# A change to a kernel

A Trainium2 kernel in Tile for eight cores. Each change is traced through the code before it is run; then its result is given, and at the end why.

## The inputs

From the reference program:

~~~python
kernel_name = 'mk_xattn_seq_d1_seqx_r2_14386f'
~~~

The reference program's inputs, by name, type and shape, before any split over the cores:

~~~text
x: bfloat16 [16, 256, 512]
ctx_512: bfloat16 [16, 256, 256]
fside_BxSxS_0: bfloat16 [16, 256, 256]
L0_xattn_a_ln1_g: bfloat16 [512]
L0_xattn_a_ln1_b: bfloat16 [512]
L0_xattn_a_ln2_g: bfloat16 [256]
L0_xattn_a_ln2_b: bfloat16 [256]
L0_xattn_a_Wq: bfloat16 [512, 512]
L0_xattn_a_bq: bfloat16 [512]
L0_xattn_a_Wk: bfloat16 [256, 512]
L0_xattn_a_bk: bfloat16 [512]
L0_xattn_a_Wv: bfloat16 [256, 512]
L0_xattn_a_bv: bfloat16 [512]
L0_xattn_a_Wo: bfloat16 [512, 512]
L0_xattn_a_bo: bfloat16 [512]
L0_xattn_v_ln1_g: bfloat16 [512]
L0_xattn_v_ln1_b: bfloat16 [512]
L0_xattn_v_ln2_g: bfloat16 [256]
L0_xattn_v_ln2_b: bfloat16 [256]
L0_xattn_v_Wq: bfloat16 [512, 512]
L0_xattn_v_bq: bfloat16 [512]
L0_xattn_v_Wk: bfloat16 [256, 512]
L0_xattn_v_bk: bfloat16 [512]
L0_xattn_v_Wv: bfloat16 [256, 512]
L0_xattn_v_bv: bfloat16 [512]
L0_xattn_v_Wo: bfloat16 [512, 512]
L0_xattn_v_bo: bfloat16 [512]
L0_xattn_ln_g: bfloat16 [512]
L0_xattn_ln_b: bfloat16 [512]
L0_xattn_fc_W: bfloat16 [512, 512]
L0_xattn_fc_b: bfloat16 [512]
~~~

## The kernel

This version passes the check below.

~~~python
from concourse import mybir
from concourse.libnrt import PhysicalAddress, get_dma_mask_from_physical, logical_to_physical_core_id
from concourse.masks import make_identity
F32 = mybir.dt.float32
BF = mybir.dt.bfloat16
ALU = mybir.AluOpType
ACTF = mybir.ActivationFunctionType
AX = mybir.AxisListType
ENG = mybir.EngineType
GROUPS = [list(range(8))]
EPS = 1e-5
SCALE = 512 ** -0.5
P = 128
QUART = ("core_a", "core_b")
ALL = ("core_a", "core_b", "hbm")
ARMS = 128
def input_shard_spec():
    spec = {
        "x": (ALL, None, None),
        "ctx_512": (ALL, None, None),
        "fside_BxSxS_0": (ALL, None, None),
    }
    for m in "av":
        n = f"L0_xattn_{m}_"
        spec[n + "Wq"] = (QUART, None)
        spec[n + "ln1_g"] = (QUART,)
        spec[n + "ln1_b"] = (QUART,)
        spec[n + "Wk"] = ("hbm", None)
        spec[n + "Wv"] = ("hbm", None)
        spec[n + "ln2_g"] = ("hbm",)
        spec[n + "ln2_b"] = ("hbm",)
        spec[n + "Wo"] = (None, QUART)
        spec[n + "bo"] = (QUART,)
    return spec
def route_to_rank0(arm):
    rank = arm.logical % 8
    phys0 = logical_to_physical_core_id(arm.logical - rank, arm.node_id_4, trn_type="TRN2")
    pa = PhysicalAddress.from_phys(phys0)
    return rank, pa, get_dma_mask_from_physical(arm.pa.phys, phys0)
ORDER = """
W Twq0 Twk0 eq0 Twq1 ek0 Twk1 eq1 A0 xs0 ek1 xs1 A1 vA_t Twv0 vA_e xr0 pe u ev0 xn0 Twv1 ue
B0 ev1 xn1 pw zs00 Tx0 Tx1 xe0 B1 pwe xe1 vB_t zs01 sendA vB_e zr0 pBe y zn00 zn01 Tz00 ye
ze00 Tz01 ze01 pc_ pce sendB rg t00 tA00 tD00 t01 vF_t vF_e xs2 xs3 fr fcs tA01 tD01 xr1
zs10 S0 fre S1 mx0 mx1 ex0 ccr xn2 cr ex1 pn0 Tx2 xn3 T0 cre zs11 Tx3 xe2 Oi0 pn1 xe3 Te0
zr1 T1 zn10 zn11 C0 Te1 Ce0 t10 tA10 tD10 O0 C1 Ce1 t11 tA11 tD11 os0 Oi1 or0 O1 on0 Tz10
os1 Tz11 ze10 or1 ze11 S2 V0 on1 S3 Ve0 mx2 V1 F0 Ve1 R0 mx3 ex2 F1 R1 pn2 ex3 T2 Te2 Oi2 C2
pn3 Ce2 T3 Te3 O2 C3 os2 Ce3 or2 Oi3 O3 on2 os3 V2 Ve2 or3 F2 on3 V3 R2 Ve3 F3 R3
""".split()
def kernel(tc, ins, outs):
    nc = tc.nc
    out = outs[0]
    PE, ACT, DVE, POOL = nc.tensor, nc.scalar, nc.vector, nc.gpsimd
    w = lambda m, n: ins[f"L0_xattn_{'av'[m]}_{n}"]
    with (
        tc.sbuf_pool(name="const", bufs=1) as cp,
        tc.sbuf_pool(name="work", bufs=4) as wk,
        tc.psum_pool(name="tp", bufs=2) as ptp,
        tc.psum_pool(name="po", bufs=3) as ppo,
        tc.psum_pool(name="pc", bufs=1) as ppc,
        tc.psum_pool(name="sc", bufs=2) as psc,
    ):
        nc.scalar.preload_act_table_set("natural_log_exp_and_others")
        allA = cp.tile([P, 8, 262], BF, name="allA")
        allB = cp.tile([P, 8, 258], BF, name="allB")
        payA = cp.tile([P, 262], BF, name="payA")
        payB = cp.tile([P, 258], BF, name="payB")
        recv = [cp.tile([P, 7, 512], BF, name=f"recv{t}") for t in range(4)]
        wq = [cp.tile([P, 512], BF, name=f"wq{m}") for m in range(2)]
        wkk = [cp.tile([P, 512], BF, name=f"wk{m}") for m in range(2)]
        wv = [cp.tile([P, 512], BF, name=f"wv{m}") for m in range(2)]
        wo = [cp.tile([P, 4, P], BF, name=f"wo{m}") for m in range(2)]
        fcw = cp.tile([P, 4, 512], BF, name="fcw")
        xt = [cp.tile([P, 512], BF, name=f"xt{t}") for t in range(4)]
        zt = [[cp.tile([P, 2, 256], BF, name=f"zt{b}{m}") for m in range(2)] for b in range(2)]
        xf = ins["x"].rearrange("b (t p) d -> p (b t) d", p=P)
        zf = [ins[n].rearrange("b (t p) d -> p (b t) d", p=P) for n in ("ctx_512", "fside_BxSxS_0")]
        fcv = ins["L0_xattn_fc_W"].rearrange("(c p) n -> p c n", p=P)
        def load_z(b):
            for m in range(2):
                nc.sync.dma_start(zt[b][m][:], zf[m][:, 2 * b:2 * b + 2, :])
        def load_x(b):
            for t in (2 * b, 2 * b + 1):
                nc.sync.dma_start(xt[t][:], xf[:, t, :])
        for m in range(2):
            nc.sync.dma_start(wq[m][:], w(m, "Wq")[:, :])
            nc.scalar.dma_start(wkk[m][:], w(m, "Wk")[:, :])
        load_x(0)
        load_z(0)
        for m in range(2):
            nc.sync.dma_start(wv[m][:], w(m, "Wv")[:, :])
            nc.sync.dma_start(wo[m][:], w(m, "Wo").rearrange("(c p) n -> p c n", p=P))
        load_x(1)
        load_z(1)
        for h in range(2):
            nc.sync.dma_start(fcw[:, 2 * h:2 * h + 2, :], fcv[:, 2 * h:2 * h + 2, :])
        ident = cp.tile([P, P], BF, name="ident")
        make_identity(nc, ident[:])
        warm = cp.tile([P, 512], BF, name="warm")
        DVE.memset(warm[:], 0.0)
        eps = cp.tile([P, 1], F32, name="eps")
        DVE.memset(eps[:], EPS)
        ones = cp.tile([1, P], BF, name="ones")
        DVE.memset(ones[:], 1.0)
        vec, span, col, colb = {}, {}, {}, {}
        groups = {
            "A": [(f"{nm}{m}", w(m, key), rows) for nm, key, rows in
                  (("bq", "bq", 4), ("b1", "ln1_b", 1), ("g1", "ln1_g", 1)) for m in range(2)],
            "B": [(f"{nm}{m}", w(m, key), rows) for nm, key, rows in
                  (("b2", "ln2_b", 1), ("bv", "bv", 4), ("bo", "bo", 1)) for m in range(2)],
            "F": [("lng", ins["L0_xattn_ln_g"], 4), ("lnb", ins["L0_xattn_ln_b"], 4)],
        }
        for tag, items in groups.items():
            v = vec[tag] = cp.tile([16, P], BF, name="vec" + tag)
            n = 0
            span[tag] = []
            for nm, src, rows in items:
                POOL.dma_start(v[n:n + rows, :], src[:].rearrange("(c p) -> c p", p=P))
                span[tag].append((nm, n, rows))
                n += rows
            if tag == "A":
                for m in range(2):
                    POOL.dma_start(payA[:, 260 + m:261 + m], w(m, "ln2_g")[:].unsqueeze(1))
        fcb = cp.tile([1, 512], BF, name="fcb")
        POOL.dma_start(fcb[:], ins["L0_xattn_fc_b"][:].unsqueeze(0))
        T = {}
        step = {}
        def stage(name):
            def keep(f):
                step[name] = f
            return keep
        def evac(eng, dst, src):
            if eng is ACT:
                eng.copy(dst, src)
            else:
                eng.tensor_copy(dst, src)
        def transposes(key, blocks):
            pt = T[key] = ptp.tile([P, 512], BF, name="ptp")
            for c, blk in enumerate(blocks):
                PE.transpose(pt[:, c * P:(c + 1) * P], blk, ident[:])
        blocks = lambda t: [t[:, c * P:(c + 1) * P] for c in range(4)]
        flat = lambda t: t[:].rearrange("p a b -> p (a b)")
        @stage("W")
        def _():
            pw = psc.tile([P, 2, 256], F32, name="psc")
            for _ in range(7):
                PE.matmul(pw[:].rearrange("p a b -> p (a b)"), warm[:, 0:P], warm[:], start=True, stop=True)
        wqT = [cp.tile([P, 512], BF, name=f"wqT{m}") for m in range(2)]
        wkT = [cp.tile([P, 512], BF, name=f"wkT{m}") for m in range(2)]
        wvT = [cp.tile([P, 512], BF, name=f"wvT{m}") for m in range(2)]
        xT = [cp.tile([P, 4, 256], BF, name=f"xT{b}") for b in range(2)]
        zn = [[cp.tile([P, 2, 256], BF, name=f"zn{b}{m}") for m in range(2)] for b in range(2)]
        zT = [[cp.tile([P, 2, 256], BF, name=f"zT{b}{m}") for m in range(2)] for b in range(2)]
        tT = [[cp.tile([P, 2, 256], BF, name=f"tT{b}{m}") for m in range(2)] for b in range(2)]
        for m in range(2):
            step[f"Twq{m}"] = lambda m=m: transposes(f"wq{m}", blocks(wq[m]))
            step[f"eq{m}"] = lambda m=m: ACT.copy(wqT[m][:], T[f"wq{m}"][:])
            step[f"Twk{m}"] = lambda m=m: transposes(f"wk{m}", blocks(wkk[m]))
            step[f"ek{m}"] = lambda m=m: DVE.tensor_copy(wkT[m][:], T[f"wk{m}"][:])
            step[f"Twv{m}"] = lambda m=m: transposes(f"wv{m}", blocks(wv[m]))
            step[f"ev{m}"] = lambda m=m: ACT.copy(wvT[m][:], T[f"wv{m}"][:])
        def vec_transpose(tag):
            n = span[tag][-1][1] + span[tag][-1][2]
            T["v" + tag] = ptp.tile([P, 512], BF, name="ptp")
            PE.transpose(T["v" + tag][:, :n], vec[tag][:n, :], ident[:n, :n])
        def vec_evac(tag):
            n = span[tag][-1][1] + span[tag][-1][2]
            vc = cp.tile([P, n], F32, name="vc" + tag)
            vcb = cp.tile([P, n], BF, name="vcb" + tag)
            DVE.tensor_copy(vc[:], T["v" + tag][:, :n])
            DVE.tensor_copy(vcb[:], T["v" + tag][:, :n])
            for nm, r, rows in span[tag]:
                col[nm], colb[nm] = vc[:, r:r + rows], vcb[:, r:r + rows]
        for tag in "ABF":
            step[f"v{tag}_t"] = lambda tag=tag: vec_transpose(tag)
            step[f"v{tag}_e"] = lambda tag=tag: vec_evac(tag)
        def project(key, wt, nm):
            pu = T[key] = ppc.tile([P, 512], F32, name="pc")
            for m in range(2):
                for c in range(4):
                    PE.matmul(pu[:, m * 4 + c:m * 4 + c + 1], wt[m][:, c * P:(c + 1) * P],
                              colb[f"{nm}{m}"], start=True, stop=True)
        def project_evac(key, nm, scale):
            u = T[key + "s"] = cp.tile([P, 8], BF, name=key + "s")
            for m in range(2):
                DVE.scalar_tensor_tensor(u[:, m * 4:m * 4 + 4], col[f"{nm}{m}"], scale,
                                         T[key][:, m * 4:m * 4 + 4], op0=ALU.mult, op1=ALU.add)
        def fold_a(m):
            if m == 0:
                T["pA"] = ppo.tile([P, 512], F32, name="po")
            for c in range(4):
                PE.matmul(T["pA"][:, m * P:(m + 1) * P], wqT[m][:, c * P:(c + 1) * P],
                          wkT[m][:, c * P:(c + 1) * P], start=c == 0, stop=c == 3)
        step["A0"], step["A1"] = lambda: fold_a(0), lambda: fold_a(1)
        step["u"] = lambda: project("u", wq, "b1")
        step["ue"] = lambda: project_evac("u", "bq", 0.25)
        @stage("pw")
        def _():
            for m in range(2):
                for c in range(4):
                    PE.matmul(T["u"][:, 8 + m:9 + m], wkT[m][:, c * P:(c + 1) * P],
                              T["us"][:, m * 4 + c:m * 4 + c + 1], start=c == 0, stop=c == 3)
        @stage("pe")
        def _():
            for m in range(2):
                DVE.tensor_scalar(payA[:, m * P:(m + 1) * P], T["pA"][:, m * P:(m + 1) * P],
                                  col[f"g1{m}"], None, op0=ALU.mult)
        @stage("pwe")
        def _():
            DVE.tensor_copy(payA[:, 256:258], T["u"][:, 8:10])
            DVE.tensor_sub(payA[:, 258:260], T["u"][:, 8:10], payA[:, 256:258])
        step["y"] = lambda: project("y", wv, "b2")
        step["ye"] = lambda: project_evac("y", "bv", 0.5)
        def fold_b(m):
            if m == 0:
                T["pB"] = ppo.tile([P, 512], F32, name="po")
            for c in range(4):
                PE.matmul(T["pB"][:, m * P:(m + 1) * P], wvT[m][:, c * P:(c + 1) * P],
                          wo[m][:, c, :], start=c == 0, stop=c == 3)
        step["B0"], step["B1"] = lambda: fold_b(0), lambda: fold_b(1)
        @stage("pc_")
        def _():
            for m in range(2):
                for c in range(4):
                    PE.matmul(T["y"][:, 8:9], wo[m][:, c, :], T["ys"][:, m * 4 + c:m * 4 + c + 1],
                              start=m + c == 0, stop=m + c == 4)
        @stage("pBe")
        def _():
            g2c = cp.tile([P, 2], F32, name="g2c")
            DVE.tensor_copy(g2c[:], payA[:, 260:262])
            for m in range(2):
                DVE.tensor_scalar(payB[:, m * P:(m + 1) * P], T["pB"][:, m * P:(m + 1) * P],
                                  g2c[:, m:m + 1], None, op0=ALU.mult)
        @stage("pce")
        def _():
            bo2 = cp.tile([P, 1], F32, name="bo2")
            DVE.tensor_add(bo2[:], col["bo0"], col["bo1"])
            ccl = cp.tile([P, 1], F32, name="ccl")
            DVE.scalar_tensor_tensor(ccl[:], bo2[:], 0.5, T["y"][:, 8:9], op0=ALU.mult, op1=ALU.add)
            DVE.tensor_copy(payB[:, 256:257], ccl[:])
            DVE.tensor_sub(payB[:, 257:258], ccl[:], payB[:, 256:257])
        def stats(src, mv):
            st = wk.tile([P, 6], F32, name="st", bufs=8)
            DVE.bn_stats(st[:], src)
            DVE.bn_aggr(mv, st[:])
        def rstd(dst, var):
            ACT.activation(dst, var, ACTF.Ln, bias=eps[:])
            ACT.activation(dst, dst, ACTF.Exp, scale=-0.5)
        def normalise(eng, dst, src, mv, rs):
            eng.tensor_scalar(dst, src, mv[:, 0:1], rs, op0=ALU.subtract, op1=ALU.mult)
        mvx = [cp.tile([P, 2, 2], F32, name=f"mvx{b}") for b in range(2)]
        rsx = [cp.tile([P, 2], F32, name=f"rsx{b}") for b in range(2)]
        mvz = [cp.tile([P, 4, 2], F32, name=f"mvz{b}") for b in range(2)]
        rsz = [cp.tile([P, 4], F32, name=f"rsz{b}") for b in range(2)]
        def x_norm(t):
            b, k = divmod(t, 2)
            xh = T[f"xh{t}"] = wk.tile([P, 512], BF, name="xh")
            normalise(DVE, xh[:], xt[t][:], mvx[b][:, k, :], rsx[b][:, k:k + 1])
        for t in range(4):
            b, k = divmod(t, 2)
            step[f"xs{t}"] = lambda t=t, b=b, k=k: stats(xt[t][:], mvx[b][:, k, :])
            step[f"xn{t}"] = lambda t=t: x_norm(t)
            step[f"Tx{t}"] = lambda t=t: transposes(f"x{t}", blocks(T[f"xh{t}"]))
            step[f"xe{t}"] = lambda t=t, b=b, k=k: ACT.copy(
                xT[b][:, :, k * P:(k + 1) * P], T[f"x{t}"][:].rearrange("p (c q) -> p c q", c=4))
        def z_stats(b, m):
            for k in range(2):
                stats(zt[b][m][:, k, :], mvz[b][:, 2 * m + k, :])
        def z_norm(b, m):
            for k in range(2):
                i = 2 * m + k
                normalise(DVE if b == 0 else POOL, zn[b][m][:, k, :], zt[b][m][:, k, :],
                          mvz[b][:, i, :], rsz[b][:, i:i + 1])
        for b in range(2):
            step[f"xr{b}"] = lambda b=b: rstd(rsx[b][:], mvx[b][:, :, 1])
            step[f"zr{b}"] = lambda b=b: rstd(rsz[b][:], mvz[b][:, :, 1])
            for m in range(2):
                step[f"zs{b}{m}"] = lambda b=b, m=m: z_stats(b, m)
                step[f"zn{b}{m}"] = lambda b=b, m=m: z_norm(b, m)
                step[f"Tz{b}{m}"] = lambda b=b, m=m: transposes(
                    f"z{b}{m}", [zn[b][m][:, k, d * P:(d + 1) * P] for d in range(2) for k in range(2)])
                step[f"ze{b}{m}"] = lambda b=b, m=m: ACT.copy(flat(zT[b][m]), T[f"z{b}{m}"][:])
        rg = cp.tile([P, 2, 2], F32, name="rg")
        g2f = cp.tile([P, 2, 2], F32, name="g2f")
        @stage("rg")
        def _():
            hl = cp.tile([P, 2, 4], F32, name="hl")
            DVE.tensor_reduce(
                hl[:], allA[:, :, 256:260].rearrange("p (i j) m -> p j m i", j=2), axis=AX.X, op=ALU.add)
            DVE.tensor_copy(g2f[:], allA[:, 0:2, 260:262])
            DVE.tensor_add(rg[:], hl[:, :, 0:2], hl[:, :, 2:4])
            DVE.tensor_mul(rg[:], rg[:], g2f[:])
        def t_mm(b, m):
            pt = T[f"t{b}{m}"] = ppo.tile([P, 512], F32, name="po")
            for j in range(2):
                for c in range(4):
                    PE.matmul(pt[:, j * 256:(j + 1) * 256], allA[:, 2 * c + j, m * P:(m + 1) * P],
                              xT[b][:, c, :], start=c == 0, stop=c == 3)
        for b in range(2):
            for m in range(2):
                step[f"t{b}{m}"] = lambda b=b, m=m: t_mm(b, m)
                step[f"tA{b}{m}"] = lambda b=b, m=m: ACT.activation(
                    tT[b][m][:, 0, :], T[f"t{b}{m}"][:, 0:256], ACTF.Identity,
                    bias=rg[:, 0, m:m + 1], scale=g2f[:, 0, m:m + 1])
                step[f"tD{b}{m}"] = lambda b=b, m=m: DVE.tensor_scalar(
                    tT[b][m][:, 1, :], T[f"t{b}{m}"][:, 256:512], g2f[:, 1, m:m + 1],
                    rg[:, 1, m:m + 1], op0=ALU.mult, op1=ALU.add)
        fcs = cp.tile([P, 4, 512], BF, name="fcs")
        frow = cp.tile([1, 512], BF, name="frow")
        crow = cp.tile([1, 512], BF, name="crow")
        @stage("fcs")
        def _():
            for c in range(4):
                POOL.tensor_scalar(fcs[:, c, :], fcw[:, c, :], col["lng"][:, c:c + 1], None, op0=ALU.mult)
        @stage("fr")
        def _():
            pF = T["fr"] = ppc.tile([P, 512], F32, name="pc")
            for c in range(4):
                PE.matmul(pF[0:1, :], colb["lnb"][:, c:c + 1], fcw[:, c, :], start=c == 0, stop=False)
            PE.matmul(pF[0:1, :], ones[:, 0:1], fcb[:], start=False, stop=True)
        step["fre"] = lambda: ACT.copy(frow[:], T["fr"][0:1, :])
        @stage("ccr")
        def _():
            ccf = cp.tile([P, 4], F32, name="ccf")
            DVE.tensor_reduce(
                ccf[:], allB[:, :, 256:258].rearrange("p (i j) h -> p i j h", j=2), axis=AX.XY, op=ALU.add)
            ccb = T["ccb"] = cp.tile([P, 4], BF, name="ccb")
            DVE.tensor_copy(ccb[:], ccf[:])
        @stage("cr")
        def _():
            pR = T["cr"] = ppc.tile([P, 512], F32, name="pc")
            for c in range(4):
                PE.matmul(pR[0:1, c * P:(c + 1) * P], T["ccb"][:, c:c + 1], ident[:], start=True, stop=True)
        step["cre"] = lambda: ACT.copy(crow[:], T["cr"][0:1, :])
        Bv = allB[:, :, 0:256].rearrange("p (i j) (m c) -> p j m i c", j=2, m=2)
        def S(t):
            b, k = divmod(t, 2)
            ps = T[f"S{t}"] = psc.tile([P, 2, 256], F32, name="psc")
            for m in range(2):
                for j in range(2):
                    PE.matmul(ps[:, m, :], tT[b][m][:, j, k * P:(k + 1) * P], zT[b][m][:, j, :],
                              start=j == 0, stop=j == 1)
        def row_max(t):
            mx = wk.tile([P, 2], F32, name="mx")
            DVE.reduce_max(mx[:].unsqueeze(2), T[f"S{t}"][:], axis=AX.X)
            nb = T[f"nb{t}"] = wk.tile([P, 2], F32, name="nb")
            DVE.tensor_scalar(nb[:], mx[:], -SCALE, None, op0=ALU.mult)
        def exps(t):
            pr = T[f"pr{t}"] = wk.tile([P, 2, 256], BF, name="pr")
            ls = T[f"ls{t}"] = wk.tile([P, 2], F32, name="ls")
            for m in range(2):
                ACT.activation(pr[:, m, :], T[f"S{t}"][:, m, :], ACTF.Exp, bias=T[f"nb{t}"][:, m:m + 1],
                               scale=SCALE, accum_out=ls[:, m:m + 1])
        def p_norm(t):
            rl = wk.tile([P, 2], F32, name="rl")
            DVE.reciprocal(rl[:], T[f"ls{t}"][:])
            pn = T[f"pn{t}"] = wk.tile([P, 2, 256], BF, name="pn")
            for m in range(2):
                DVE.tensor_scalar(pn[:, m, :], T[f"pr{t}"][:, m, :], rl[:, m:m + 1], None, op0=ALU.mult)
        def p_evac(t):
            pT = T[f"pT{t}"] = wk.tile([P, 4, P], BF, name="pT")
            DVE.tensor_copy(flat(pT), T[f"p{t}"][:])
        def ctx(t):
            b = t // 2
            pc = T[f"C{t}"] = ppc.tile([P, 512], F32, name="pc")
            for m in range(2):
                for d in range(2):
                    for k in range(2):
                        PE.matmul(pc[:, (2 * m + d) * P:(2 * m + d + 1) * P],
                                  zn[b][m][:, k, d * P:(d + 1) * P], T[f"pT{t}"][:, 2 * m + k, :],
                                  start=k == 0, stop=k == 1)
        def ctx_evac(t):
            cT = T[f"cT{t}"] = wk.tile([P, 4, P], BF, name="cT")
            ACT.copy(flat(cT), T[f"C{t}"][:])
        def o_init(t):
            po = T[f"o{t}"] = ppo.tile([P, 512], F32, name="po")
            PE.matmul(po[:], ident[:], xt[t][:], start=True, stop=False)
            PE.matmul(po[:], ones[:], crow[:], start=False, stop=False)
        def o_mm(t):
            for m in range(2):
                for d in range(2):
                    PE.matmul(T[f"o{t}"][:].rearrange("p (i c) -> p i c", i=4), T[f"cT{t}"][:, 2 * m + d, :],
                              Bv[:, d, m], start=False, stop=m + d == 2)
        def o_stats(t):
            T[f"mv{t}"] = wk.tile([P, 2], F32, name="mvo")
            stats(T[f"o{t}"][:], T[f"mv{t}"][:])
        def o_rstd(t):
            T[f"rs{t}"] = wk.tile([P, 1], F32, name="rso")
            rstd(T[f"rs{t}"][:], T[f"mv{t}"][:, 1:2])
        def o_norm(t):
            oh = T[f"oh{t}"] = wk.tile([P, 512], BF, name="oh")
            normalise(DVE, oh[:], T[f"o{t}"][:], T[f"mv{t}"], T[f"rs{t}"][:])
        def oT_evac(t):
            oT = T[f"oT{t}"] = wk.tile([P, 4, P], BF, name="oT")
            ACT.copy(flat(oT), T[f"v{t}"][:])
        def fc(t):
            po = T[f"o{t}"]
            PE.matmul(po[:], ones[:], frow[:], start=False, stop=False, skip_group_check=True)
            for c in range(4):
                PE.matmul(po[:], T[f"oT{t}"][:, c, :], fcs[:, c, :], start=False, stop=c == 3,
                          skip_group_check=True)
        of = out.rearrange("(r b) (t p) d -> p (b t) r d", b=2, p=P)
        coll = tc.collective(replica_groups=GROUPS, sems=6,
                             shared_outs=[allA[:], allB[:]] + [r[:] for r in recv])
        def result(t):
            res = wk.tile([P, 512], BF, name="res")
            ACT.copy(res[:], T[f"o{t}"][:])
            for arm in tc.SwitchCoreId([ENG.Pool, ENG.SP], n=ARMS):
                rank, pa, mask = route_to_rank0(arm)
                if rank:
                    cc.remote_dma(recv[t][:, rank - 1, :], res[:], remote_sem=cc.sems[2 + t],
                                  pid=pa.pnc, routing_id=pa.rid, dma_engine_mask=mask)
                else:
                    masks = [get_dma_mask_from_physical(
                        logical_to_physical_core_id(arm.logical + r, arm.node_id_4, trn_type="TRN2"),
                        arm.pa.phys) for r in range(1, 8)]
                    nc.sync.dma_start(of[:, t, 0], res[:])
                    cc.wait_inc(cc.sems[2 + t], sum(k.bit_count() for k in masks), acquire=[recv[t][:]])
                    nc.sync.dma_start(of[:, t, 1:8], recv[t][:])
        for t in range(4):
            for nm, f in (("S", S), ("mx", row_max), ("ex", exps), ("pn", p_norm), ("Te", p_evac), ("C", ctx),
                          ("Ce", ctx_evac), ("Oi", o_init), ("O", o_mm), ("os", o_stats), ("or", o_rstd),
                          ("on", o_norm), ("Ve", oT_evac), ("F", fc), ("R", result)):
                step[f"{nm}{t}"] = lambda f=f, t=t: f(t)
            step[f"T{t}"] = lambda t=t: transposes(
                f"p{t}", [T[f"pn{t}"][:, m, k * P:(k + 1) * P] for m in range(2) for k in range(2)])
            step[f"V{t}"] = lambda t=t: transposes(f"v{t}", blocks(T[f"oh{t}"]))
        def send(pay, every, s):
            inc = cc.remote_dma_broadcast_einops(every[:], pay[:], remote_sem=cc.sems[s],
                                                 repeat="R p f -> S p R f")
            return lambda: cc.wait_inc(cc.sems[s], inc, acquire=[every[:]])
        with coll as cc, tc.manual_schedule(engines={ENG.PE, ENG.Activation, ENG.DVE}):
            for name in ORDER:
                if name == "sendA":
                    T["waitA"] = send(payA, allA, 0)
                elif name == "sendB":
                    waitB = send(payB, allB, 1)
                    T["waitA"]()
                    waitB()
                else:
                    step[name]()
~~~

## The check

Each version is built for the chip and then run in the instruction-level simulator with its race detector on. The run must end, and the outputs must be finite and agree with the reference within bounds. A version can fail by a data race, a semaphore race, a deadlock, NaN or inf, wrong values, a read of memory that it has not written, or a refusal by the build. The simulator fills memory that was never written with NaN and refuses most reads of bytes that still belong to an earlier tile. Tile gives a tile its slot at its first write; tiles of one tag take their slots in the order in which the code first writes them, while other ready work may be reordered; a deadlock over slots is found when the kernel is built.

## Change 1, to the kernel above

~~~diff
--- before.py
+++ after.py
@@ -38,17 +38,22 @@
     pa = PhysicalAddress.from_phys(phys0)
     return rank, pa, get_dma_mask_from_physical(arm.pa.phys, phys0)
 ORDER = """
-W Twq0 Twk0 eq0 Twq1 ek0 Twk1 eq1 A0 xs0 ek1 xs1 A1 vA_t Twv0 vA_e xr0 pe u ev0 xn0 Twv1 ue
-B0 ev1 xn1 pw zs00 Tx0 Tx1 xe0 B1 pwe xe1 vB_t zs01 sendA vB_e zr0 pBe y zn00 zn01 Tz00 ye
-ze00 Tz01 ze01 pc_ pce sendB rg t00 tA00 tD00 t01 vF_t vF_e xs2 xs3 fr fcs tA01 tD01 xr1
-zs10 S0 fre S1 mx0 mx1 ex0 ccr xn2 cr ex1 pn0 Tx2 xn3 T0 cre zs11 Tx3 xe2 Oi0 pn1 xe3 Te0
-zr1 T1 zn10 zn11 C0 Te1 Ce0 t10 tA10 tD10 O0 C1 Ce1 t11 tA11 tD11 os0 Oi1 or0 O1 on0 Tz10
-os1 Tz11 ze10 or1 ze11 S2 V0 on1 S3 Ve0 mx2 V1 F0 Ve1 R0 mx3 ex2 F1 R1 pn2 ex3 T2 Te2 Oi2 C2
-pn3 Ce2 T3 Te3 O2 C3 os2 Ce3 or2 Oi3 O3 on2 os3 V2 Ve2 or3 F2 on3 V3 R2 Ve3 F3 R3
+W Twk0 Twk1 ek0:D ek1:A Twq0 xs0 Twq1 eq0:A zs00 eq1:A A0 vA_t A1 vA_e Twv0 xs1 u pe:D Twv1
+xr0 ue ev1:D xn1:A pw ev0:D pwe xn0:A B0 xs3 sendA Tx1 B1 xe1:A vB_t zs10 pBe:A Tx0 xe0:A
+vB_e zs01 y vF_t t01 ye zr0 rg vF_e zn00:A zn01:D pc_ t00 xs2 tA01:A tD01:A pce Tz01 Tz00
+xr1 tD00:D sendB fr tA00:A ze00:D xn3:P ze01:D xn2:A zs11 S0 fre:D Tx2 zr1 Tx3 xe2:A mx0 S1
+zn11:P cm xe3:D ex0 mx1 zn10:D t10 ex1 pn0 ccr cme:A Tz11 pn1 Tz10 tD10:A tA10:D t11 fs0:P
+ze11:A ze10:D fs3:D cr tA11:A tD11:D T1 T0 cre:A Te1:D S3 Te0:A xc0:D C1 xc1:D fs2:P S2 mx3
+Ce1:A xc3:D ex3 O1 mx2 xc2:D ex2 pn3 C0 ob1:D fs1:P T3 Ce0:A pn2 V1 of1:D Te3:A O0 os1 Ve1:A
+or1 C3 os0 ob0:A T2 Ce3:A F1 of0:P Te2:D or0 V0 R1 O3 Ve0:D F0 os3 ob3:A of3:P V3 or3 R0 C2
+Ve3:A Ce2:A Fa3 O2 Ra3 Fb3 ob2:A os2 V2 of2:P Rb3 or2 Ve2:D F2 R2
 """.split()
+FIRST_USE = {"A": ("rg", "t00", "t01", "t10", "t11"), "B": ("ccr",)}
+WAVES = {"0": (0, 0, 512), "1": (1, 0, 512), "2": (2, 0, 512), "a3": (3, 0, 256), "b3": (3, 256, 256)}
 def kernel(tc, ins, outs):
     nc = tc.nc
     out = outs[0]
+    ENGINES = {"A": nc.scalar, "D": nc.vector, "P": nc.gpsimd}
     PE, ACT, DVE, POOL = nc.tensor, nc.scalar, nc.vector, nc.gpsimd
     w = lambda m, n: ins[f"L0_xattn_{'av'[m]}_{n}"]
     with (
@@ -64,7 +69,7 @@
         allB = cp.tile([P, 8, 258], BF, name="allB")
         payA = cp.tile([P, 262], BF, name="payA")
         payB = cp.tile([P, 258], BF, name="payB")
-        recv = [cp.tile([P, 7, 512], BF, name=f"recv{t}") for t in range(4)]
+        recv = {w: cp.tile([P, 7, WAVES[w][2]], BF, name="recv" + w) for w in WAVES}
         wq = [cp.tile([P, 512], BF, name=f"wq{m}") for m in range(2)]
         wkk = [cp.tile([P, 512], BF, name=f"wk{m}") for m in range(2)]
         wv = [cp.tile([P, 512], BF, name=f"wv{m}") for m in range(2)]
@@ -84,6 +89,9 @@
         for m in range(2):
             nc.sync.dma_start(wq[m][:], w(m, "Wq")[:, :])
             nc.scalar.dma_start(wkk[m][:], w(m, "Wk")[:, :])
+        vecA = cp.tile([16, P], BF, name="vecA")
+        for m in range(2):
+            nc.scalar.dma_start(vecA[4 * m:4 * m + 4, :], w(m, "bq")[:].rearrange("(c p) -> c p", p=P))
         load_x(0)
         load_z(0)
         for m in range(2):
@@ -110,11 +118,12 @@
             "F": [("lng", ins["L0_xattn_ln_g"], 4), ("lnb", ins["L0_xattn_ln_b"], 4)],
         }
         for tag, items in groups.items():
-            v = vec[tag] = cp.tile([16, P], BF, name="vec" + tag)
+            v = vec[tag] = vecA if tag == "A" else cp.tile([16, P], BF, name="vec" + tag)
             n = 0
             span[tag] = []
             for nm, src, rows in items:
-                POOL.dma_start(v[n:n + rows, :], src[:].rearrange("(c p) -> c p", p=P))
+                if not nm.startswith("bq"):
+                    POOL.dma_start(v[n:n + rows, :], src[:].rearrange("(c p) -> c p", p=P))
                 span[tag].append((nm, n, rows))
                 n += rows
             if tag == "A":
@@ -128,6 +137,11 @@
             def keep(f):
                 step[name] = f
             return keep
+        def scaled(eng, dst, src, scale):
+            if eng is ACT:
+                ACT.activation(dst, src, ACTF.Identity, scale=scale)
+            else:
+                DVE.tensor_scalar(dst, src, scale, None, op0=ALU.mult)
         def evac(eng, dst, src):
             if eng is ACT:
                 eng.copy(dst, src)
@@ -153,11 +167,11 @@
         tT = [[cp.tile([P, 2, 256], BF, name=f"tT{b}{m}") for m in range(2)] for b in range(2)]
         for m in range(2):
             step[f"Twq{m}"] = lambda m=m: transposes(f"wq{m}", blocks(wq[m]))
-            step[f"eq{m}"] = lambda m=m: ACT.copy(wqT[m][:], T[f"wq{m}"][:])
+            step[f"eq{m}"] = lambda e, m=m: evac(e, wqT[m][:], T[f"wq{m}"][:])
             step[f"Twk{m}"] = lambda m=m: transposes(f"wk{m}", blocks(wkk[m]))
-            step[f"ek{m}"] = lambda m=m: DVE.tensor_copy(wkT[m][:], T[f"wk{m}"][:])
+            step[f"ek{m}"] = lambda e, m=m: evac(e, wkT[m][:], T[f"wk{m}"][:])
             step[f"Twv{m}"] = lambda m=m: transposes(f"wv{m}", blocks(wv[m]))
-            step[f"ev{m}"] = lambda m=m: ACT.copy(wvT[m][:], T[f"wv{m}"][:])
+            step[f"ev{m}"] = lambda e, m=m: evac(e, wvT[m][:], T[f"wv{m}"][:])
         def vec_transpose(tag):
             n = span[tag][-1][1] + span[tag][-1][2]
             T["v" + tag] = ptp.tile([P, 512], BF, name="ptp")
@@ -200,10 +214,9 @@
                     PE.matmul(T["u"][:, 8 + m:9 + m], wkT[m][:, c * P:(c + 1) * P],
                               T["us"][:, m * 4 + c:m * 4 + c + 1], start=c == 0, stop=c == 3)
         @stage("pe")
-        def _():
-            for m in range(2):
-                DVE.tensor_scalar(payA[:, m * P:(m + 1) * P], T["pA"][:, m * P:(m + 1) * P],
-                                  col[f"g1{m}"], None, op0=ALU.mult)
+        def _(e):
+            for m in range(2):
+                scaled(e, payA[:, m * P:(m + 1) * P], T["pA"][:, m * P:(m + 1) * P], col[f"g1{m}"])
         @stage("pwe")
         def _():
             DVE.tensor_copy(payA[:, 256:258], T["u"][:, 8:10])
@@ -224,12 +237,11 @@
                     PE.matmul(T["y"][:, 8:9], wo[m][:, c, :], T["ys"][:, m * 4 + c:m * 4 + c + 1],
                               start=m + c == 0, stop=m + c == 4)
         @stage("pBe")
-        def _():
+        def _(e):
             g2c = cp.tile([P, 2], F32, name="g2c")
             DVE.tensor_copy(g2c[:], payA[:, 260:262])
             for m in range(2):
-                DVE.tensor_scalar(payB[:, m * P:(m + 1) * P], T["pB"][:, m * P:(m + 1) * P],
-                                  g2c[:, m:m + 1], None, op0=ALU.mult)
+                scaled(e, payB[:, m * P:(m + 1) * P], T["pB"][:, m * P:(m + 1) * P], g2c[:, m:m + 1])
         @stage("pce")
         def _():
             bo2 = cp.tile([P, 1], F32, name="bo2")
@@ -246,39 +258,47 @@
             ACT.activation(dst, var, ACTF.Ln, bias=eps[:])
             ACT.activation(dst, dst, ACTF.Exp, scale=-0.5)
         def normalise(eng, dst, src, mv, rs):
-            eng.tensor_scalar(dst, src, mv[:, 0:1], rs, op0=ALU.subtract, op1=ALU.mult)
+            if eng is ACT:
+                nb = wk.tile([P, 1], F32, name="nbias", bufs=8)
+                DVE.scalar_tensor_tensor(nb[:], mv[:, 0:1], -1.0, rs, op0=ALU.mult, op1=ALU.mult)
+                ACT.activation(dst, src, ACTF.Identity, bias=nb[:], scale=rs)
+            else:
+                eng.tensor_scalar(dst, src, mv[:, 0:1], rs, op0=ALU.subtract, op1=ALU.mult)
         mvx = [cp.tile([P, 2, 2], F32, name=f"mvx{b}") for b in range(2)]
         rsx = [cp.tile([P, 2], F32, name=f"rsx{b}") for b in range(2)]
         mvz = [cp.tile([P, 4, 2], F32, name=f"mvz{b}") for b in range(2)]
         rsz = [cp.tile([P, 4], F32, name=f"rsz{b}") for b in range(2)]
-        def x_norm(t):
+        def x_norm(e, t):
             b, k = divmod(t, 2)
             xh = T[f"xh{t}"] = wk.tile([P, 512], BF, name="xh")
-            normalise(DVE, xh[:], xt[t][:], mvx[b][:, k, :], rsx[b][:, k:k + 1])
+            normalise(e, xh[:], xt[t][:], mvx[b][:, k, :], rsx[b][:, k:k + 1])
         for t in range(4):
             b, k = divmod(t, 2)
             step[f"xs{t}"] = lambda t=t, b=b, k=k: stats(xt[t][:], mvx[b][:, k, :])
-            step[f"xn{t}"] = lambda t=t: x_norm(t)
+            step[f"xn{t}"] = lambda e, t=t: x_norm(e, t)
             step[f"Tx{t}"] = lambda t=t: transposes(f"x{t}", blocks(T[f"xh{t}"]))
-            step[f"xe{t}"] = lambda t=t, b=b, k=k: ACT.copy(
-                xT[b][:, :, k * P:(k + 1) * P], T[f"x{t}"][:].rearrange("p (c q) -> p c q", c=4))
+            step[f"xe{t}"] = lambda e, t=t, b=b, k=k: evac(
+                e, xT[b][:, :, k * P:(k + 1) * P], T[f"x{t}"][:].rearrange("p (c q) -> p c q", c=4))
         def z_stats(b, m):
+            st = [wk.tile([P, 6], F32, name="st", bufs=8) for _ in range(2)]
             for k in range(2):
-                stats(zt[b][m][:, k, :], mvz[b][:, 2 * m + k, :])
-        def z_norm(b, m):
+                DVE.bn_stats(st[k][:], zt[b][m][:, k, :])
+            for k in range(2):
+                DVE.bn_aggr(mvz[b][:, 2 * m + k, :], st[k][:])
+        def z_norm(e, b, m):
             for k in range(2):
                 i = 2 * m + k
-                normalise(DVE if b == 0 else POOL, zn[b][m][:, k, :], zt[b][m][:, k, :],
+                normalise(e, zn[b][m][:, k, :], zt[b][m][:, k, :],
                           mvz[b][:, i, :], rsz[b][:, i:i + 1])
         for b in range(2):
             step[f"xr{b}"] = lambda b=b: rstd(rsx[b][:], mvx[b][:, :, 1])
             step[f"zr{b}"] = lambda b=b: rstd(rsz[b][:], mvz[b][:, :, 1])
             for m in range(2):
                 step[f"zs{b}{m}"] = lambda b=b, m=m: z_stats(b, m)
-                step[f"zn{b}{m}"] = lambda b=b, m=m: z_norm(b, m)
+                step[f"zn{b}{m}"] = lambda e, b=b, m=m: z_norm(e, b, m)
                 step[f"Tz{b}{m}"] = lambda b=b, m=m: transposes(
                     f"z{b}{m}", [zn[b][m][:, k, d * P:(d + 1) * P] for d in range(2) for k in range(2)])
-                step[f"ze{b}{m}"] = lambda b=b, m=m: ACT.copy(flat(zT[b][m]), T[f"z{b}{m}"][:])
+                step[f"ze{b}{m}"] = lambda e, b=b, m=m: evac(e, flat(zT[b][m]), T[f"z{b}{m}"][:])
         rg = cp.tile([P, 2, 2], F32, name="rg")
         g2f = cp.tile([P, 2, 2], F32, name="g2f")
         @stage("rg")
@@ -286,7 +306,7 @@
             hl = cp.tile([P, 2, 4], F32, name="hl")
             DVE.tensor_reduce(
                 hl[:], allA[:, :, 256:260].rearrange("p (i j) m -> p j m i", j=2), axis=AX.X, op=ALU.add)
-            DVE.tensor_copy(g2f[:], allA[:, 0:2, 260:262])
+            DVE.tensor_scalar(g2f[:], allA[:, 0:2, 260:262], SCALE, None, op0=ALU.mult)
             DVE.tensor_add(rg[:], hl[:, :, 0:2], hl[:, :, 2:4])
             DVE.tensor_mul(rg[:], rg[:], g2f[:])
         def t_mm(b, m):
@@ -295,29 +315,46 @@
                 for c in range(4):
                     PE.matmul(pt[:, j * 256:(j + 1) * 256], allA[:, 2 * c + j, m * P:(m + 1) * P],
                               xT[b][:, c, :], start=c == 0, stop=c == 3)
+        def t_evac(e, b, m, j):
+            dst, src = tT[b][m][:, j, :], T[f"t{b}{m}"][:, j * 256:(j + 1) * 256]
+            g, r = g2f[:, j, m:m + 1], rg[:, j, m:m + 1]
+            if e is ACT:
+                ACT.activation(dst, src, ACTF.Identity, bias=r, scale=g)
+            else:
+                DVE.tensor_scalar(dst, src, g, r, op0=ALU.mult, op1=ALU.add)
         for b in range(2):
             for m in range(2):
                 step[f"t{b}{m}"] = lambda b=b, m=m: t_mm(b, m)
-                step[f"tA{b}{m}"] = lambda b=b, m=m: ACT.activation(
-                    tT[b][m][:, 0, :], T[f"t{b}{m}"][:, 0:256], ACTF.Identity,
-                    bias=rg[:, 0, m:m + 1], scale=g2f[:, 0, m:m + 1])
-                step[f"tD{b}{m}"] = lambda b=b, m=m: DVE.tensor_scalar(
-                    tT[b][m][:, 1, :], T[f"t{b}{m}"][:, 256:512], g2f[:, 1, m:m + 1],
-                    rg[:, 1, m:m + 1], op0=ALU.mult, op1=ALU.add)
+                step[f"tA{b}{m}"] = lambda e, b=b, m=m: t_evac(e, b, m, 0)
+                step[f"tD{b}{m}"] = lambda e, b=b, m=m: t_evac(e, b, m, 1)
         fcs = cp.tile([P, 4, 512], BF, name="fcs")
-        frow = cp.tile([1, 512], BF, name="frow")
-        crow = cp.tile([1, 512], BF, name="crow")
-        @stage("fcs")
-        def _():
-            for c in range(4):
-                POOL.tensor_scalar(fcs[:, c, :], fcw[:, c, :], col["lng"][:, c:c + 1], None, op0=ALU.mult)
+        fmean = cp.tile([P, 512], F32, name="fmean")
+        frow = cp.tile([P, 512], BF, name="frow")
+        crow = cp.tile([P, 512], BF, name="crow")
+        rows = lambda c: c.broadcast_to([P, P])
+        @stage("cm")
+        def _():
+            pM = T["cm"] = ppc.tile([P, 512], F32, name="pc")
+            for c in range(4):
+                PE.matmul(pM[:], rows(colb["lng"][:, c:c + 1]), fcw[:, c, :], start=c == 0, stop=c == 3)
+        step["cme"] = lambda e: scaled(e, fmean[:], T["cm"][:], 1.0 / 512)
+        def fc_scale(e, c):
+            if e is DVE:
+                e.scalar_tensor_tensor(fcs[:, c, :], fcw[:, c, :], col["lng"][:, c:c + 1], fmean[:],
+                                       op0=ALU.mult, op1=ALU.subtract)
+            else:
+                fg = wk.tile([P, 512], F32, name="fg", bufs=2)
+                e.tensor_scalar(fg[:], fcw[:, c, :], col["lng"][:, c:c + 1], None, op0=ALU.mult)
+                e.tensor_sub(fcs[:, c, :], fg[:], fmean[:])
+        for c in range(4):
+            step[f"fs{c}"] = lambda e, c=c: fc_scale(e, c)
         @stage("fr")
         def _():
             pF = T["fr"] = ppc.tile([P, 512], F32, name="pc")
             for c in range(4):
-                PE.matmul(pF[0:1, :], colb["lnb"][:, c:c + 1], fcw[:, c, :], start=c == 0, stop=False)
-            PE.matmul(pF[0:1, :], ones[:, 0:1], fcb[:], start=False, stop=True)
-        step["fre"] = lambda: ACT.copy(frow[:], T["fr"][0:1, :])
+                PE.matmul(pF[:], rows(colb["lnb"][:, c:c + 1]), fcw[:, c, :], start=c == 0, stop=False)
+            PE.matmul(pF[:], ones[:], fcb[:], start=False, stop=True)
+        step["fre"] = lambda e: evac(e, frow[:], T["fr"][:])
         @stage("ccr")
         def _():
             ccf = cp.tile([P, 4], F32, name="ccf")
@@ -329,8 +366,11 @@
         def _():
             pR = T["cr"] = ppc.tile([P, 512], F32, name="pc")
             for c in range(4):
-                PE.matmul(pR[0:1, c * P:(c + 1) * P], T["ccb"][:, c:c + 1], ident[:], start=True, stop=True)
-        step["cre"] = lambda: ACT.copy(crow[:], T["cr"][0:1, :])
+                PE.matmul(pR[:, c * P:(c + 1) * P], rows(T["ccb"][:, c:c + 1]), ident[:], start=True, stop=True)
+        step["cre"] = lambda e: evac(e, crow[:], T["cr"][:])
+        xc = [cp.tile([P, 512], BF, name=f"xc{t}") for t in range(4)]
+        for t in range(4):
+            step[f"xc{t}"] = lambda e, t=t: e.tensor_add(xc[t][:], xt[t][:], crow[:])
         Bv = allB[:, :, 0:256].rearrange("p (i j) (m c) -> p j m i c", j=2, m=2)
         def S(t):
             b, k = divmod(t, 2)
@@ -340,25 +380,23 @@
                     PE.matmul(ps[:, m, :], tT[b][m][:, j, k * P:(k + 1) * P], zT[b][m][:, j, :],
                               start=j == 0, stop=j == 1)
         def row_max(t):
-            mx = wk.tile([P, 2], F32, name="mx")
-            DVE.reduce_max(mx[:].unsqueeze(2), T[f"S{t}"][:], axis=AX.X)
             nb = T[f"nb{t}"] = wk.tile([P, 2], F32, name="nb")
-            DVE.tensor_scalar(nb[:], mx[:], -SCALE, None, op0=ALU.mult)
+            DVE.reduce_max(nb[:].unsqueeze(2), T[f"S{t}"][:], axis=AX.X, negate=True)
         def exps(t):
             pr = T[f"pr{t}"] = wk.tile([P, 2, 256], BF, name="pr")
             ls = T[f"ls{t}"] = wk.tile([P, 2], F32, name="ls")
             for m in range(2):
                 ACT.activation(pr[:, m, :], T[f"S{t}"][:, m, :], ACTF.Exp, bias=T[f"nb{t}"][:, m:m + 1],
-                               scale=SCALE, accum_out=ls[:, m:m + 1])
+                               accum_out=ls[:, m:m + 1])
         def p_norm(t):
             rl = wk.tile([P, 2], F32, name="rl")
             DVE.reciprocal(rl[:], T[f"ls{t}"][:])
             pn = T[f"pn{t}"] = wk.tile([P, 2, 256], BF, name="pn")
             for m in range(2):
                 DVE.tensor_scalar(pn[:, m, :], T[f"pr{t}"][:, m, :], rl[:, m:m + 1], None, op0=ALU.mult)
-        def p_evac(t):
+        def p_evac(e, t):
             pT = T[f"pT{t}"] = wk.tile([P, 4, P], BF, name="pT")
-            DVE.tensor_copy(flat(pT), T[f"p{t}"][:])
+            evac(e, flat(pT), T[f"p{t}"][:])
         def ctx(t):
             b = t // 2
             pc = T[f"C{t}"] = ppc.tile([P, 512], F32, name="pc")
@@ -368,73 +406,85 @@
                         PE.matmul(pc[:, (2 * m + d) * P:(2 * m + d + 1) * P],
                                   zn[b][m][:, k, d * P:(d + 1) * P], T[f"pT{t}"][:, 2 * m + k, :],
                                   start=k == 0, stop=k == 1)
-        def ctx_evac(t):
+        def ctx_evac(e, t):
             cT = T[f"cT{t}"] = wk.tile([P, 4, P], BF, name="cT")
-            ACT.copy(flat(cT), T[f"C{t}"][:])
-        def o_init(t):
+            evac(e, flat(cT), T[f"C{t}"][:])
+        def o_mm(t):
             po = T[f"o{t}"] = ppo.tile([P, 512], F32, name="po")
-            PE.matmul(po[:], ident[:], xt[t][:], start=True, stop=False)
-            PE.matmul(po[:], ones[:], crow[:], start=False, stop=False)
-        def o_mm(t):
+            PE.matmul(po[:], ident[:], xc[t][:], start=True, stop=False)
             for m in range(2):
                 for d in range(2):
-                    PE.matmul(T[f"o{t}"][:].rearrange("p (i c) -> p i c", i=4), T[f"cT{t}"][:, 2 * m + d, :],
+                    PE.matmul(po[:].rearrange("p (i c) -> p i c", i=4), T[f"cT{t}"][:, 2 * m + d, :],
                               Bv[:, d, m], start=False, stop=m + d == 2)
+        def o_evac(e, t):
+            ob = T[f"ob{t}"] = wk.tile([P, 512], BF, name="ob")
+            evac(e, ob[:], T[f"o{t}"][:])
         def o_stats(t):
             T[f"mv{t}"] = wk.tile([P, 2], F32, name="mvo")
             stats(T[f"o{t}"][:], T[f"mv{t}"][:])
         def o_rstd(t):
             T[f"rs{t}"] = wk.tile([P, 1], F32, name="rso")
             rstd(T[f"rs{t}"][:], T[f"mv{t}"][:, 1:2])
-        def o_norm(t):
-            oh = T[f"oh{t}"] = wk.tile([P, 512], BF, name="oh")
-            normalise(DVE, oh[:], T[f"o{t}"][:], T[f"mv{t}"], T[f"rs{t}"][:])
-        def oT_evac(t):
+        def o_row(e, t):
+            r = T[f"of{t}"] = wk.tile([P, 512], F32, name="of")
+            e.tensor_add(r[:], T[f"ob{t}"][:], frow[:])
+        def oT_evac(e, t):
             oT = T[f"oT{t}"] = wk.tile([P, 4, P], BF, name="oT")
-            ACT.copy(flat(oT), T[f"v{t}"][:])
-        def fc(t):
-            po = T[f"o{t}"]
-            PE.matmul(po[:], ones[:], frow[:], start=False, stop=False, skip_group_check=True)
-            for c in range(4):
-                PE.matmul(po[:], T[f"oT{t}"][:, c, :], fcs[:, c, :], start=False, stop=c == 3,
-                          skip_group_check=True)
+            evac(e, flat(oT), T[f"v{t}"][:])
+        def fc(w):
+            t, lo, n = WAVES[w]
+            pf = T["F" + w] = ppo.tile([P, 512], F32, name="po")
+            for c in range(4):
+                PE.matmul(pf[:, 0:n], T[f"oT{t}"][:, c, :], fcs[:, c, lo:lo + n], start=c == 0, stop=c == 3)
         of = out.rearrange("(r b) (t p) d -> p (b t) r d", b=2, p=P)
-        coll = tc.collective(replica_groups=GROUPS, sems=6,
-                             shared_outs=[allA[:], allB[:]] + [r[:] for r in recv])
-        def result(t):
-            res = wk.tile([P, 512], BF, name="res")
-            ACT.copy(res[:], T[f"o{t}"][:])
+        coll = tc.collective(replica_groups=GROUPS, sems=2 + len(WAVES),
+                             shared_outs=[allA[:], allB[:]] + [r[:] for r in recv.values()])
+        def result(w):
+            t, lo, n = WAVES[w]
+            sem = cc.sems[2 + list(WAVES).index(w)]
+            res = wk.tile([P, n], BF, name=f"res{n}")
+            DVE.scalar_tensor_tensor(res[:], T["F" + w][:, 0:n], T[f"rs{t}"][:], T[f"of{t}"][:, lo:lo + n],
+                                     op0=ALU.mult, op1=ALU.add)
             for arm in tc.SwitchCoreId([ENG.Pool, ENG.SP], n=ARMS):
                 rank, pa, mask = route_to_rank0(arm)
                 if rank:
-                    cc.remote_dma(recv[t][:, rank - 1, :], res[:], remote_sem=cc.sems[2 + t],
+                    cc.remote_dma(recv[w][:, rank - 1, :], res[:], remote_sem=sem,
                                   pid=pa.pnc, routing_id=pa.rid, dma_engine_mask=mask)
                 else:
                     masks = [get_dma_mask_from_physical(
                         logical_to_physical_core_id(arm.logical + r, arm.node_id_4, trn_type="TRN2"),
                         arm.pa.phys) for r in range(1, 8)]
-                    nc.sync.dma_start(of[:, t, 0], res[:])
-                    cc.wait_inc(cc.sems[2 + t], sum(k.bit_count() for k in masks), acquire=[recv[t][:]])
-                    nc.sync.dma_start(of[:, t, 1:8], recv[t][:])
+                    nc.sync.dma_start(of[:, t, 0, lo:lo + n], res[:])
+                    cc.wait_inc(sem, sum(k.bit_count() for k in masks), acquire=[recv[w][:]])
+                    nc.sync.dma_start(of[:, t, 1:8, lo:lo + n], recv[w][:])
         for t in range(4):
-            for nm, f in (("S", S), ("mx", row_max), ("ex", exps), ("pn", p_norm), ("Te", p_evac), ("C", ctx),
-                          ("Ce", ctx_evac), ("Oi", o_init), ("O", o_mm), ("os", o_stats), ("or", o_rstd),
-                          ("on", o_norm), ("Ve", oT_evac), ("F", fc), ("R", result)):
+            for nm, f in (("S", S), ("mx", row_max), ("ex", exps), ("pn", p_norm), ("C", ctx),
+                          ("O", o_mm), ("os", o_stats), ("or", o_rstd)):
                 step[f"{nm}{t}"] = lambda f=f, t=t: f(t)
+            for nm, f in (("Te", p_evac), ("Ce", ctx_evac), ("ob", o_evac), ("of", o_row), ("Ve", oT_evac)):
+                step[f"{nm}{t}"] = lambda e, f=f, t=t: f(e, t)
             step[f"T{t}"] = lambda t=t: transposes(
                 f"p{t}", [T[f"pn{t}"][:, m, k * P:(k + 1) * P] for m in range(2) for k in range(2)])
-            step[f"V{t}"] = lambda t=t: transposes(f"v{t}", blocks(T[f"oh{t}"]))
+            step[f"V{t}"] = lambda t=t: transposes(f"v{t}", blocks(T[f"ob{t}"]))
+        for wave in WAVES:
+            step["F" + wave] = lambda wave=wave: fc(wave)
+            step["R" + wave] = lambda wave=wave: result(wave)
         def send(pay, every, s):
             inc = cc.remote_dma_broadcast_einops(every[:], pay[:], remote_sem=cc.sems[s],
                                                  repeat="R p f -> S p R f")
             return lambda: cc.wait_inc(cc.sems[s], inc, acquire=[every[:]])
+        arrive = {}
         with coll as cc, tc.manual_schedule(engines={ENG.PE, ENG.Activation, ENG.DVE}):
-            for name in ORDER:
+            for token in ORDER:
+                name, _, eng = token.partition(":")
+                for pay in ("A", "B"):
+                    if name in FIRST_USE[pay] and pay in arrive:
+                        arrive.pop(pay)()
                 if name == "sendA":
-                    T["waitA"] = send(payA, allA, 0)
+                    arrive["A"] = send(payA, allA, 0)
                 elif name == "sendB":
-                    waitB = send(payB, allB, 1)
-                    T["waitA"]()
-                    waitB()
+                    arrive["B"] = send(payB, allB, 1)
+                elif eng:
+                    step[name](ENGINES[eng])
                 else:
                     step[name]()
~~~

### Trace

1. Hunks in order.
 - `ORDER` is rewritten with `name:engine` tokens. `FIRST_USE`, `WAVES` and `ENGINES` are new.
 - `recv` becomes five tiles (three of width 512, two of 256).
 - `vecA` is allocated early, and its `bq` rows move to the ACT queue.
 - `scaled` is new, and the evacuations take an engine.
 - `pe`/`pBe` go through `scaled`. `normalise` gains an ACT branch with tag `nbias`. `z_stats` is split into two loops.
 - `SCALE` moves into `g2f`, and `t_evac` covers `tA`/`tD`.
 - `fmean`, `cm`, `cme` and `fs0..3` are new. `frow`/`crow` become 128 rows, and `xc` replaces `Oi`.
 - `row_max` uses `negate=True`.
 - `ob`/`of` replace `oh`, `fc` takes its own `po` bank, and `result` works by wave with sems 2..6.
 - The A and B waits move to first use.

2. `ORDER` against `step`: does each token fit its signature? Steps that now take `e` are eq, ek, ev, pe, pBe, xn, xe, zn, ze, tA, tD, cme, fs, fre, cre, xc, Te, Ce, ob, of and Ve. Every such token carries a suffix, and `u`, `ue`, `pwe`, `pce`, `cm`, `cr`, `ccr`, `F*` and `R*` carry none. Each index 0..3 of xs, xn, Tx, xe, S, T, C, O, os, or, ob, of, V and Ve appears once. The `F`/`R` suffixes match the `WAVES` keys.

3. Names. `rows` was a loop variable in the `groups` loop and is later rebound by `rows = lambda c: ...`. The loop has finished by then, and `vec_evac` binds its own local. `w` in the `recv` comprehension, `fc(w)` and `result(w)` is local. No clash remains.

4. `vecA` layout: bq0 at 0..3, bq1 at 4..7, b1 at 8 and 9, g1 at 10 and 11. The ACT queue writes `vecA[4 * m:4 * m + 4, :]`, rows 0..7. Pool skips `bq` but still runs `n += rows`, so rows 8..11 come from Pool. `vec_transpose` reads 12 rows, all written.

5. `pc` has one bank. Its owners in order are u, y, fr, cm, cr, C1, C0, C3, C2. Last readers: `pwe` precedes `y`; `pce` precedes `fr`; `fre:D` precedes `cm`; `cme:A` precedes `cr`; `cre:A` precedes `C1`; `Ce1` precedes `C0`; `Ce0` precedes `C3`; `Ce3` precedes `C2`. No owner waits for something behind it on its own queue.

6. `po` has three banks. First writes: pA, pB, t01, t00, t10, t11, O1, O0, F1, O3, F0, Fa3, O2, Fb3, F2.
 - First trips: t00 is fourth and needs pA free, and `pe:D` is far ahead. t10 needs pB, read by `pBe:A` earlier. t11 needs t01, whose `tA01`/`tD01` are earlier.
 - Middle: O1 needs t00 (`tD00`, `tA00` earlier), O0 needs t10, F1 needs t11. O3 is tenth and needs O1: `ob1` and `os1` are earlier.
 - Last: F0 needs O0 (`os0`, `ob0` earlier). Fa3 needs F1, and `R1` precedes O3. O2 needs O3 (`os3`, `ob3` earlier). Fb3 needs F0 (`R0` earlier). F2 needs Fa3, and `Ra3` precedes Fb3.
 No slot cycle exists.

7. `ptp` has two banks. The tight spots are: Twv1 after `vA_e`; Tx0 after `xe1`; vF_t after `xe0` and `vB_e`; Tz01 and Tz00 after `vF_e`; T3 and V1 after `Te1` and `Te0`; T2 after `Te3`. V0 follows `Ve1`, V3 follows `Te2`, V2 follows `Ve0`. `psc`: S3 follows `ex0`, S2 follows `ex1`. PSUM totals 2+3+1+2 = 8 banks, as before.

8. Is anything read before it is written?
 - `xn1` and `xn0` use `rsx[0]`, and `xr0` follows xs0 and xs1. `zr0` follows zs00 and zs01; `zr1` follows zs10 and zs11; `xr1` follows xs2 and xs3.
 - `t01` needs both halves of `xT[0]`, and `xe1` and `xe0` precede it. `t10` follows `xe2` and `xe3`.
 - `S0` needs four `tT` parts and `ze00`/`ze01`, all earlier; `S3` follows `tA11`/`tD11` and `ze10`/`ze11`.
 - `fs0:P` follows `cme:A`. `F1` is after fs0, fs3, fs2 and fs1. `xc0` follows `cre`. `R1` needs `or1` and `of1`, both earlier.
 These close by program order, from which Tile derives its semaphores.

9. Moved waits. `arrive.pop("A")()` runs at `t01`, ahead of `rg`; `arrive.pop("B")()` runs at `ccr`, ahead of every `Bv` read (first in O1). Can the A wait deadlock with B's send? `pce` follows `rg` on DVE, so `sendB` on each core depends on A arriving. A depends only on each core's `sendA`, which has payA from `pe`, `pwe` and the DMA. No step of `ORDER` before `sendA` waits on a peer. B likewise needs only A. No cycle between cores forms.

10. Result waves. The sem is `cc.sems[2 + list(WAVES).index(w)]`: 2, 3, 4, 5, 6, with `sems=2 + len(WAVES)` = 7. Each sem has one wait. `recv` slots are `rank - 1`, 0..6, disjoint. For a3 the output is columns 0..255, for b3 256..511, so together they cover tile 3. Rank 0 may stall on R1 while `of3:P` waits, but other ranks need nothing more from rank 0.

11. Arithmetic of the LayerNorm fold. `cm` gives sum over k of g·W in every row, because the stationary operand repeats one column. `cme` scales by 1/512, so fcs = gW − mean. Then rs·(o@fcs) = rs·(o@gW − mu·colsum), the normalised product. `of` = o + lnb·W + fc_b, matching the old accumulation onto `po`. `fr` adds `ones` [1,128] against `fcb` [1,512], which suits the full rows.

12. Scale. `g2f` carries SCALE, and `rg` is multiplied by that `g2f`, so both terms of t are scaled once. `nb` = −max of scaled S, and `exps` drops its scale. This agrees with exp(SCALE·(S−max)). `cr` puts ccb[n] in every row, and `xc` = x + c, seeding `o_mm` with `start=True` on the whole bank. By the Trainium skill on PSUM, the later matmuls then accumulate.

13. Legality. Pool's compute steps touch only SBUF, among others xh, zn, fcw, fmean, fg, ob, frow. `R` reads one PSUM tensor (`T["F"+w]`) plus SBUF `of` and pointer `rs`, inside the one-PSUM-input limit that the Trainium skill gives for VectorE. The broadcast stationary has step 0, within the stated column-step range. Does `os0` on DVE beside `ob0:A` collide on one bank? Both read one tile, and Tile serialises a same-bank pair of engines. `negate` on `reduce_max` and `broadcast_to` are builder features whose lines are not printed.

14. Rotation in `wk`: `nbias` is used five times over 8 slots (xn1, xn0, zn00 twice, xn2); `ob`, `of` and `xh` four times over 4. `fg` has three uses over 2, all on Pool, each consumed by the following subtract. `recv` bytes stay at 28,672; growth is about 18 KiB, far from the limit.

15. Weighing. No fault was found. The riskiest new access is `t01` reading `allA` before `sendB` has been issued, closed by `if name in FIRST_USE[pay] and pay in arrive`. Residual doubt lies in builder checks on the new arguments and in bf16 rounding of `ob` and `fcs`. The forecast is a pass.

Verdict before the run: it passes the check (chance of passing: 79 in 100).

### Result

The version passed the check.

## Why change 1 passed

A near version read memory that it had not written, or went out of bounds:

~~~text
concourse.bass_interp.WorkerFailure: Worker process crashed during simulation: 5 (exit code 1), 6 (exit code 1), 7 (exit code 1)
Worker 5 raised RuntimeError: Attempt to read data for sbuf tensor allA_113 (id: 6) accessed memory that's uninitialized
(The other workers' errors are in this exception's `raised`, and on stderr.)
~~~

From that version to this one (the hunks that bear on the fault; one other is left out):

~~~diff
--- before.py
+++ after.py
@@ -39,14 +39,15 @@
     return rank, pa, get_dma_mask_from_physical(arm.pa.phys, phys0)
 ORDER = """
-W Twk0 Twk1 ek0:D ek1:D Twq0 xs0 Twq1 eq0:A xs1 eq1:A A0 vA_t A1 vA_e Twv0 xr0 zs01 u pe:A
-xn1:P Twv1 ev0:A ue zs00 pw ev1:A B0 xn0:A B1 pwe Tx1 xs2 sendA zr0 Tx0 xe1:A pBe:D zn00:A
-vB_t xe0:D vB_e xs3 y zn01:A Tz00 ye vF_t t01 rg ze00:A vF_e xr1 zs10 pc_ tA01:A Tz01 xn3:P
-t00 pce xn2:A tD01:D ze01:A zs11 Tx2 sendB tA00:A fr tD00:D zr1 xe2:D zn10:A S0 fre:D S1 mx0
-zn11:A Tx3 Tz10 mx1 cm ex0 xe3:D ze10:D ccr t11 ex1 cme:D pn0 fs2:P cr pn1 tD11:A Tz11 fs3:D
-T0 cre:A t10 tA11:D Te0:A xc0:D xc2:P ze11:A xc3:D C0 tD10:A tA10:D T1 Ce0:A S3 fs0:P Te1:A
-O0 mx3 ex3 xc1:P C1 ob0:D S2 Ce1:A os0 fs1:P V0 O1 Ve0:A of0:D pn3 or0 mx2 T3 ob1:D F0 ex2
-Te3:D of1:D V1 pn2 C3 Ve1:A R0 T2 Ce3:A F1 os1 Te2:D or1 O3 R1 C2 ob3:A os3 Ce2:A of3:P V3
-or3 Ve3:D O2 Fa3 ob2:D Fb3 Ra3 V2 os2 Ve2:A of2:D or2 F2 Rb3 R2
+W Twk0 Twk1 ek0:D ek1:A Twq0 xs0 Twq1 eq0:A zs00 eq1:A A0 vA_t A1 vA_e Twv0 xs1 u pe:D Twv1
+xr0 ue ev1:D xn1:A pw ev0:D pwe xn0:A B0 xs3 sendA Tx1 B1 xe1:A vB_t zs10 pBe:A Tx0 xe0:A
+vB_e zs01 y vF_t t01 ye zr0 rg vF_e zn00:A zn01:D pc_ t00 xs2 tA01:A tD01:A pce Tz01 Tz00
+xr1 tD00:D sendB fr tA00:A ze00:D xn3:P ze01:D xn2:A zs11 S0 fre:D Tx2 zr1 Tx3 xe2:A mx0 S1
+zn11:P cm xe3:D ex0 mx1 zn10:D t10 ex1 pn0 ccr cme:A Tz11 pn1 Tz10 tD10:A tA10:D t11 fs0:P
+ze11:A ze10:D fs3:D cr tA11:A tD11:D T1 T0 cre:A Te1:D S3 Te0:A xc0:D C1 xc1:D fs2:P S2 mx3
+Ce1:A xc3:D ex3 O1 mx2 xc2:D ex2 pn3 C0 ob1:D fs1:P T3 Ce0:A pn2 V1 of1:D Te3:A O0 os1 Ve1:A
+or1 C3 os0 ob0:A T2 Ce3:A F1 of0:P Te2:D or0 V0 R1 O3 Ve0:D F0 os3 ob3:A of3:P V3 or3 R0 C2
+Ve3:A Ce2:A Fa3 O2 Ra3 Fb3 ob2:A os2 V2 of2:P Rb3 or2 Ve2:D F2 R2
 """.split()
+FIRST_USE = {"A": ("rg", "t00", "t01", "t10", "t11"), "B": ("ccr",)}
 WAVES = {"0": (0, 0, 512), "1": (1, 0, 512), "2": (2, 0, 512), "a3": (3, 0, 256), "b3": (3, 256, 256)}
 def kernel(tc, ins, outs):
@@ -472,13 +474,15 @@
                                                  repeat="R p f -> S p R f")
             return lambda: cc.wait_inc(cc.sems[s], inc, acquire=[every[:]])
+        arrive = {}
         with coll as cc, tc.manual_schedule(engines={ENG.PE, ENG.Activation, ENG.DVE}):
             for token in ORDER:
                 name, _, eng = token.partition(":")
+                for pay in ("A", "B"):
+                    if name in FIRST_USE[pay] and pay in arrive:
+                        arrive.pop(pay)()
                 if name == "sendA":
-                    wait_a = send(payA, allA, 0)
+                    arrive["A"] = send(payA, allA, 0)
                 elif name == "sendB":
-                    wait_b = send(payB, allB, 1)
-                    wait_a()
-                    wait_b()
+                    arrive["B"] = send(payB, allB, 1)
                 elif eng:
                     step[name](ENGINES[eng])
~~~

The weak place is the read of `allA`. `allA` is filled only by the broadcast of `payA`, and the new `ORDER` puts `t01` and `rg` before `sendB`. By default `cc.wait_inc` executes nothing; it makes this core's later accesses to the buffers in `acquire=` wait for the count (a settled fact of the tools). So it must be traced after the send and before the first read.

In this version, `if name in FIRST_USE[pay] and pay in arrive` runs `arrive.pop(pay)()` at `t01`. That is after `sendA` and before the matmuls of `t_mm` and the reduce in `rg`.

The near version also ordered `sendA`, then `t01`, `rg`, then `sendB`, but called `wait_a()` only in the `sendB` branch. The reads in `t01` and `rg` were traced with no arrival to wait for. Its run stopped with `allA_113` "accessed memory that's uninitialized". The message does not name the reader; likely it is `t01` or `rg`.

In the kernel before the change the late wait was safe, because its `ORDER` has `sendB` directly before `rg` and `t00`.

The B wait is placed at `ccr`, ahead of the first `Bv` read in `O1`. Pool rotation also holds: each reused `po`, `pc` and `ptp` bank has its last reader earlier in `ORDER`. Hardware: not run.

The trace in hindsight. Step 9 decided it, and step 15 names an access that likely failed in the near version (the message does not name the reader), with the line that guards it. Step 14 is false in "growth is about 18 KiB": `xc` 4, `fmean` 2, `fg` 4, `ob` 4, `of` 8 and `res256` 2, less `oh` 4, give about 20 KiB; 18 is what remains if `res256` is left out. Step 10's "may stall on R1" rests on a guess: `wait_inc` holds no engine by default, and the read of `recv` is issued by `nc.sync`. Step 13 left `negate` and `broadcast_to` open as unprinted builder features. The pass settles that the build takes them, and that the bf16 rounding of `ob` and `fcs` stays within the check's bounds.

To carry over. When a reordering moves the first read of a broadcast buffer, check that the `wait_inc` naming it in `acquire=` is still traced between the send and that read; an announcement made later does not protect earlier reads.
